# A change to a kernel

A Trainium2 kernel in raw Bass. Each change is traced through the code before it is run; then its result is given, and at the end why.

## The inputs

The reference program's inputs, by name, type and shape:

~~~text
L0_attn_x: float32 [4, 512, 256]
L0_attn_W_q: float32 [256, 256]
L0_attn_W_k: float32 [256, 256]
L0_attn_W_v: float32 [256, 256]
L0_attn_W_o: float32 [256, 256]
L0_ffn_Wr: float32 [256, 12]
L0_ffn_br: float32 [12]
L0_ffn_w1: float32 [12, 256, 640]
L0_ffn_b1: float32 [12, 640]
L0_ffn_w2: float32 [12, 640, 256]
L0_ffn_b2: float32 [12, 256]
L0_ffn_Wp1: float32 [256, 128]
L0_ffn_bp1: float32 [128]
L0_ffn_Wp2: float32 [128, 1]
L0_ffn_bp2: float32 [1]
L1_attn_kv_k: float32 [32, 128, 256]
L1_attn_kv_v: float32 [32, 128, 256]
L1_attn_Wq: float32 [256, 256]
L1_attn_Wo: float32 [256, 256]
L1_ffn_gate_w: float32 [8, 256]
L1_ffn_w_gate: float32 [8, 256, 176]
L1_ffn_w_up: float32 [8, 256, 176]
L1_ffn_w_down: float32 [8, 176, 256]
L1_ffn_shgate_w: float32 [256]
L1_ffn_shw_gate: float32 [256, 352]
L1_ffn_shw_up: float32 [256, 352]
L1_ffn_shw_down: float32 [352, 256]
~~~

## The kernel

This version passes the check below. Parts that the changes do not touch are left out, as marked.

~~~python
from contextlib import ExitStack
import concourse.bass as bass
from concourse import mybir
F32 = mybir.dt.float32
F32R = mybir.dt.float32r
BF16 = mybir.dt.bfloat16
F16 = mybir.dt.float16
U32 = mybir.dt.uint32
I32 = mybir.dt.int32
ACT = mybir.ActivationFunctionType
ALU = mybir.AluOpType
X = mybir.AxisListType.X
P = 128
D = 256
KD = D // P
NB = 4
S = 512
NT = NB * S // P
TB = S // P
EPS = 1e-5
E0, TOP0, I0 = 12, 3, 640
NI = I0 // P
PAIRS = TOP0 * NT
NBLK = (TOP0 * NB * S + E0 * (P - 1)) // P
HEADS, DH = 16, 16
KEYS = 4096
NKT = KEYS // P
HG = 4
NG = HEADS // HG
PARTS = 3
QP = 2
# ... lines 32 to 36 left out
NP = HG // 2
# ... lines 38 to 44 left out
def build(nc, a, out):
    with ExitStack() as ctx:
        arrivals = ctx.enter_context(ExitStack())
        def sb(name, shape, dt=F32, stack=ctx, side=None):
            return stack.enter_context(nc.sbuf_tensor(name, shape, dt, side=side))
        def sem(name):
            return ctx.enter_context(nc.semaphore(name))
        ps = ctx.enter_context(nc.psum_tensor("banks", [P, 8, 512], F32))
        kparts = nc.dram_tensor("key_parts", [QP, D, KEYS], F32, kind="Internal").ap()
        qparts = nc.dram_tensor("query_parts", [QP, D, NB * S], F32, kind="Internal").ap()
        normed = nc.dram_tensor("normed_rows", [NB * S, D], F32, kind="Internal").ap()
        placed = nc.dram_tensor("expert_rows", [TOP0 * NB * S + NBLK * P, D], F32, kind="Internal").ap()
        x = sb("x", [P, NT, D])
        ident = sb("ident", [P, P])
        xn = sb("xn", [P, TB, D])
        xnT = sb("xnT", [P, KD, S])
        mhalf = sb("mhalf", [P, TB])
        acc = sb("acc", [P, NT, D])
        fac = sb("fac", [P, NB])
        iota_i = sb("iota_i", [P, E0], I32)
        iota = sb("iota", [P, E0])
        ones = sb("ones", [P, P])
        wp1 = sb("wp1", [P, KD, P])
        bp1, wp2, bp2 = (sb(n, [P, 1]) for n in ("bp1", "wp2", "bp2"))
        wot = sb("wot", [P, KD, D])
        wqt = sb("wqt", [P, KD, D])
        x_loaded = [sem(f"x_loaded{h}") for h in range(2)]
        setup_done, qkv_in, load_w = sem("setup_done"), sem("qkv_in"), sem("load_w")
        step = sem("vector_step")
        def sems(names):
            return [sem(n) for n in names.split()]
        def clear(*used):
            with nc.Block() as block:
                @block.gpsimd
                def _(pool):
                    for s in used[0::4]:
                        pool.sem_clear(s)
                @block.sync
                def _(sp):
                    for s in used[1::4]:
                        sp.sem_clear(s)
                @block.scalar
                def _(act):
                    for s in used[2::4]:
                        act.sem_clear(s)
                @block.vector
                def _(dve):
                    for s in used[3::4]:
                        dve.sem_clear(s)
        class Chain:
            def __init__(self, dve, n=0):
                self.dve, self.n = dve, n
            def __call__(self, ins):
                ins.then_inc(step, 1)
                self.n += 1
            def wait(self):
                self.dve.wait_ge(step, self.n)
# ... lines 102 to 115 stand in the diff
                nc.vector.bn_stats(L.stats[:, t, :], rows(t)).then_inc(L.stats_done, 1)
            dve.wait_ge(L.stats_done, TB * (n + 1))
            for t in range(TB):
                nc.vector.bn_aggr(L.meanvar[:, t, :], L.stats[:, t, :]).then_inc(L.aggr_done, 1)
            dve.wait_ge(L.aggr_done, TB * (n + 1))
            nc.vector.tensor_scalar(L.vareps[:], L.meanvar[:, :, 1], EPS, None, ALU.add).then_inc(L.var_done, 1)
        def norm_apply(dve, n, rows, L):
            dve.wait_ge(L.rstd_done, n + 1)
            if n:
                dve.wait_ge(L.turned, n)
            for t in range(TB):
                nc.vector.tensor_scalar(L.xn[:, t, :], rows(t), L.meanvar[:, t, 0:1], L.rstd[:, t:t + 1],
                                        ALU.subtract, ALU.mult).then_inc(L.norm_done, 1)
# ... lines 129 to 131 left out
        def norm_pool(pool, n, L):
            pool.wait_ge(L.var_done, n + 1)
            nc.gpsimd.tensor_tensor(L.rstd[:], L.vareps[:], mhalf[:], ALU.pow).then_inc(L.rstd_done, 1)
        def norm_scalar(act, n, L):
            act.wait_ge(L.turned, n + 1)
            for k in range(KD):
                nc.scalar.copy(L.xnT[:, k, :], ps[:, L.bank + k, :]).then_inc(L.taken, 1)
        def turn_tile(pe, n, t, L):
            pe.wait_ge(L.norm_done, TB * n + t + 1)
            for k in range(KD):
                mm = nc.tensor.transpose(ps[:, L.bank + k, t * P:(t + 1) * P], L.xn[:, t, k * P:(k + 1) * P], ident[:])
            if t == TB - 1:
                mm.then_inc(L.turned, 1)
# ... lines 145 to 151 stand in the diff
                          hit=[TOP0, nt, E0], whit=[TOP0, nt, E0])
            return [sb(n + tag, [P] + sh, U32 if n == "topi" else F32, stack) for n, sh in shapes.items()]
# ... lines 154 to 172 left out
        def choose_hits(ch, nt, ne, ntop):
# ... lines 174 to 177 left out
            ch.wait()
# ... lines 179 to 184 stand in the diff
            (z, ez, zmax, zsum, zrec, probs, top, topi, topf, dtop, etop, tsum, trec, wtop, hit, whit) = choice_buffers(l0, NT, "_0")
# ... lines 186 to 190 left out
            w2all = s0("w2all", [P, E0, NI, D])
# ... lines 192 to 205 left out
            def load_x(sp, h):
                tiles = slice(h * NT // 2, (h + 1) * NT // 2)
                sp.dma_start(x[:, tiles, :], a["x"].rearrange("(t p) d -> p t d", p=P)[:, tiles, :]).then_inc(x_loaded[h], 16)
            with nc.Block() as block:
# ... lines 210 to 241 left out
                def _(dve):
                    nc.vector.memset(ones[:], 1.0)
                    dve.wait_ge(setup_done, 3)
                    nc.vector.tensor_copy(iota[:], iota_i[:])
                    nc.vector.memset(mhalf[:], -0.5)
                    dve.wait_ge(consts_set, 4)
                    nc.vector.tensor_copy(upto[:], upto_i[:])
# ... lines 249 to 261 stand in the diff
                        self.pm = sb("pm" + tag, [P, TB, S], F32, at)
# ... lines 263 to 273 stand in the diff
                PAIRS_OF_BATCHES = NB // 2
# ... lines 275 to 277 left out
                with nc.Block() as block:
# ... lines 279 to 405 left out
                    def _(act):
                        for it in range(PAIRS_OF_BATCHES):
# ... lines 408 to 411 left out
                            for L in lanes:
                                for m in range(KD):
# ... lines 414 to 416 left out
                                    nc.scalar.activation(L.qT[:, m, :], ps[:, L.bank + 2 + m, :], ACT.Copy,
                                                         scale=scale).then_inc(L.q_taken, 1)
# ... lines 419 to 440 left out
                    def _(dve):
# ... lines 442 to 461 left out
                        for it in range(PAIRS_OF_BATCHES):
# ... lines 463 to 478 left out
                            for L in lanes:
                                for j, kb in enumerate((0, 2)):
                                    dve.wait_ge(L.pT_mm, TB * it + kb + 1)
                                    nc.vector.tensor_copy(L.pT[:, kb, :], ps[:, L.bank + kb, :]).then_inc(L.pT_dve, 1)
                                nc.vector.reciprocal(L.rrec[:], L.rsum[:]).then_inc(L.rrec_done, 1)
                            if it + 1 < PAIRS_OF_BATCHES:
                                dve.wait_ge(x_loaded[1], 16)
                                for c, L in enumerate(lanes):
                                    norm_vector(dve, it + 1, rows_of(it + 1, c), L)
                            for c, L in enumerate(lanes):
                                add_result(c, it)
                                dve.wait_ge(L.pT_mm, TB * (it + 1))
# ... lines 491 to 497 stand in the diff
                    return sb(name, shape, dt, ex)
# ... lines 499 to 503 left out
                placed_hit = se("placed_hit", [P, TOP0, NT, E0])
# ... lines 505 to 522 left out
                XG, W1R, YO = 2 * TB, 3, 3
# ... lines 524 to 528 left out
                yo = [se(f"yo{i}", [P, D]) for i in range(YO)]
                KC = 256
                NKC = KEYS // KC
# ... lines 532 to 538 stand in the diff
                owners_ready, sources_ready, targets_ready, bias_mm, bias_taken, keys_high, key_parts, keys_in, keys_out = \
                    fill_sems = ex_sems("owners_ready sources_ready targets_ready bias_mm bias_taken keys_high key_parts keys_in keys_out")
                x_turned, xT_taken, h_mm, h_taken, y_mm, y_taken = block_sems = ex_sems(
                    "x_turned xT_taken h_mm h_taken y_mm y_taken")
# ... lines 543 to 555 stand in the diff
                    return 3 * n + 2
# ... lines 557 to 569 left out
                with nc.Block() as block:
                    @block.sync
                    def _(sp):
                        cols = lambda n: slice(n * KC, (n + 1) * KC)
                        sp.wait_ge(owners_ready, 1)
                        for b in range(NBLK):
# ... lines 576 to 589 left out
                            if b in KEY_STORE:
# ... lines 591 to 594 left out
                                for s in range(QP):
# ... lines 596 to 607 stand in the diff
                            if b >= XG:
                                pool.wait_ge(x_turned, b - XG + 1)
                            nc.gpsimd.indirect_dma_start(xg[b % XG], None, normed,
                                                         bass.IndirectOffsetOnAxis(ap=source_i[:, b:b + 1], axis=0)
                                                         ).then_inc(xg_in[b % XG], 16)
                        def scatter(b):
                            pool.wait_ge(y_taken, b + 1)
                            nc.gpsimd.indirect_dma_start(placed, bass.IndirectOffsetOnAxis(ap=target_i[:, b:b + 1], axis=0),
                                                         yo[b % YO][:], None).then_inc(y_out[b % YO], 16)
# ... lines 617 to 625 left out
                    def _(pe):
# ... lines 627 to 675 left out
                        for b in range(NBLK):
# ... lines 677 to 690 left out
                            if b in BIAS_MM:
# ... lines 692 to 694 left out
                                else:
                                    pe.wait_ge(bias_taken, j)
                                for i in range(2):
                                    t = 2 * j + i
# ... lines 699 to 716 stand in the diff
                                experts = owners_of(mybir.EngineType.Activation, b)
# ... lines 718 to 740 left out
                    def _(dve):
# ... lines 742 to 852 left out
                        for b in range(NBLK):
# ... lines 854 to 856 left out
                            if b >= YO:
                                dve.wait_ge(y_out[b % YO], 16 * (b // YO))
                            nc.vector.tensor_scalar(yo[b % YO][:], ps[:, YB + b % 2, 0:D], wblock[:, b:b + 1], None, ALU.mult
                                                    ).then_inc(y_taken, 1)
                            if b in KEY_SPLIT:
# ... lines 862 to 878 stand in the diff
        gate_in, rows1_out = sems("gate_in rows1_out")
# ... lines 880 to 891 left out
        with ExitStack() as l1:
            l1_used = []
            def l1_sems(names):
                made = [l1.enter_context(nc.semaphore(n)) for n in names.split()]
                l1_used.extend(made)
                return made
            kst = [sb(f"kst{i}", [P, NP, KEYS], F32R, l1) for i in range(2)]
            qst = [sb(f"qst{i}", [P, NP, S], F32R, l1) for i in range(NB)]
            vcur = [sb(f"vcur{i}", [P, NKT, HG, VC], F32, l1) for i in range(2)]
            pring = sb("pring", [P, 2 * HG, S], F32, l1)
            osb = sb("osb", [P, S], F32, l1)
            bc = sb("bc", [P, S], F32, l1)
            sums = sb("sums", [P, HG * S // P], F32, l1)
# ... lines 905 to 911 left out
            q_loaded = l1_sems(" ".join(f"q_loaded{i}" for i in range(NB)))
            v_loaded = l1_sems("v_loaded0 v_loaded1")
# ... lines 914 to 920 stand in the diff
                    sp.dma_start(f32(kst[i][row:row + QP]).rearrange("o h c -> o (h c)").rearrange("o (n c) -> o n c", c=P),
                                 ones[0:QP, :].unsqueeze(1).to_broadcast([QP, NP * KEYS // P, P])).then_inc(done, 16)
# ... lines 923 to 931 left out
            def load_keys(sp, i, g, done, cols=slice(0, KEYS)):
                for r in range(2):
                    for s in range(SIDE):
                        src = kparts[K_PART[s]].rearrange("(q a r) c -> a r q c", a=2, r=DH)[r, :, g * NP:(g + 1) * NP, :]
                        sp.dma_start(f32(kst[i][r * HALF + s * DH:r * HALF + (s + 1) * DH, :, cols]), src[:, :, cols]).then_inc(done, 16)
# ... lines 937 to 940 left out
            ZC = 64
# ... lines 942 to 956 stand in the diff
            def load_maxima(sp, B):
# ... lines 958 to 961 left out
            NU = TB * (KEYS // 512) * (HG // 2)
            def max_unit(u, i, keys, base):
                qt, kb, hp = u // 16, (u % 16) // 2, u % 2
                for r in range(2):
                    rows = slice(r * HALF, r * HALF + ROWS)
                    mm = nc.tensor.matmul(ps[:, base + r, :], qst[i][rows, hp, qt * P:(qt + 1) * P],
                                          keys[rows, hp, kb * 512:(kb + 1) * 512], start=True, stop=True)
                return mm
# ... lines 970 to 976 stand in the diff
                dve.wait_ge(max_done, B + 1)
                nc.vector.tensor_copy(mparts[:, :, 0], mneg[:].rearrange("p (r n) -> p r n", r=2)).then_inc(high_done, 1)
            def max_low(dve, B):
                dve.wait_ge(high_done, B + 1)
                nc.vector.tensor_tensor(mparts[:, :, 1], mneg[:].rearrange("p (r n) -> p r n", r=2), f32(mparts[:, :, 0]), ALU.subtract
# ... lines 982 to 986 left out
                nc.vector.transpose(mrows[:], f32(mparts[:]).rearrange("p r s n -> p (r s n)")).then_inc(rows_ready, 1)
# ... lines 988 to 998 stand in the diff
                        if m == 0:
                            act.wait_ge(q_stored, 16 * KD * b)
                        nc.scalar.copy(qsp[:, 0, m], ps[:, 2 + m, :]).then_inc(q_split, 1)
# ... lines 1002 to 1038 stand in the diff
                        sp.wait_ge(q_stored, 16 * KD * NB)
                        for b in range(1, NB - 1):
                            sp.wait_ge(q_loaded[b], 16 * Q_DMAS)
# ... lines 1042 to 1078 stand in the diff
                            if u in PIECE:
                                b, i = PIECE[u]
                                if i < TB:
                                    turn_tile(pe, b, i, main)
                                else:
# ... lines 1084 to 1157 stand in the diff
            aT = acc[:].rearrange("p t d -> p (t d)").rearrange("p (b k s) -> p b k s", b=NB, k=KD)
            FRONTS = [[-4, -3, -1, 0, 1], [2, 3, 6, 7, 9], [11, 12, 15, 16, 18]]
# ... lines 1160 to 1176 left out
            stage_in, score_mm, exp_done, value_mm, sums_taken, unit_mm, unit_taken, sums_in, rec_done, recs_out, spread_in, out_done, packed, late_in = \
# ... lines 1178 to 1459 left out
        with ExitStack() as l3:
            def s3(name, shape, dt=F32):
                return sb(name, shape, dt, l3)
            def l3_sems(names):
                return [l3.enter_context(nc.semaphore(n)) for n in names.split()]
# ... lines 1465 to 1490 left out
            XG, YO = 8, 3
# ... lines 1492 to 1938 left out
~~~

## The check

Each version is built for the chip and then run in the instruction-level simulator with its race detector on. The run must end, and the outputs must be finite and agree with the reference within bounds. A version can fail by a data race, a semaphore race, a deadlock, NaN or inf, wrong values, a read of memory that it has not written, or a refusal by the build. The simulator fills memory that was never written with NaN and refuses most reads of bytes that still belong to an earlier tile. The race detector takes semaphore waits and drains, with what follows from them, as order. Queue order serves between TensorE's matmuls and transposes, except in the row-tile case below; on another engine it does not order a compute instruction's write after an earlier compute instruction's read, whatever the distance. It also counts as data races, when nothing orders them, two engines on one PSUM bank and 32-partition quadrant, reads included; two matmuls from different row tiles of one tiling mode into one bank and quadrant; and two Pool instructions in which different Q7 cores both read or both write the same 16 partitions, the cores being counted from each operand's start partition. A wait on an engine's compute instruction covers its earlier compute instructions. Most reads of SBUF or PSUM bytes last written under another tensor's name are refused, padding included.

## Change 1, to the kernel above

~~~diff
--- before.py
+++ after.py
@@ -102,14 +102,14 @@
         def f32(t):
             return t.bitcast(F32)
         class Lane:
-            def __init__(self, tag, bank, xn, xnT, stack):
+            def __init__(self, tag, bank, xn, xnT, stack, sem_stack):
                 self.bank, self.xn, self.xnT = bank, xn, xnT
                 self.stats = sb("stats" + tag, [P, TB, 6], F32, stack)
                 self.meanvar = sb("meanvar" + tag, [P, TB, 2], F32, stack)
                 self.vareps = sb("vareps" + tag, [P, TB], F32, stack)
                 self.rstd = sb("rstd" + tag, [P, TB], F32, stack)
                 self.stats_done, self.aggr_done, self.var_done, self.rstd_done, self.norm_done, self.turned, self.taken = self.norm_sems = (
-                    [stack.enter_context(nc.semaphore(n + tag))
+                    [sem_stack.enter_context(nc.semaphore(n + tag))
                      for n in ("ln_stats", "ln_aggr", "ln_var", "ln_rstd", "ln_norm", "ln_turned", "ln_taken")])
         def norm_stats(dve, n, rows, L):
             for t in range(TB):
@@ -145,7 +145,7 @@
         def norm_tensor(pe, n, L):
             for t in range(TB):
                 turn_tile(pe, n, t, L)
-        main = Lane("", 0, xn, xnT, ctx)
+        main = Lane("", 0, xn, xnT, ctx, ctx)
         def choice_buffers(stack, nt, tag):
             shapes = dict(z=[nt, E0], ez=[nt, E0], zmax=[nt], zsum=[nt], zrec=[nt], probs=[nt, E0], top=[nt, 8], topi=[nt, 8],
                           topf=[nt, 8], dtop=[nt, TOP0], etop=[nt, TOP0], tsum=[nt], trec=[nt], wtop=[nt, TOP0],
@@ -179,6 +179,7 @@
             for k in range(ntop):
                 ch(nc.vector.tensor_tensor(hit[:, k, 0:nt, 0:ne], iota[:, 0:ne].unsqueeze(1).to_broadcast([P, nt, ne]),
                                            topf[:, 0:nt, k:k + 1].to_broadcast([P, nt, ne]), ALU.is_equal))
+        steps = [0]
         with ExitStack() as l0:
             def s0(name, shape, dt=F32):
                 return sb(name, shape, dt, l0)
@@ -249,13 +250,14 @@
                     nc.vector.tensor_copy(token[:], token_i[:])
                     nc.vector.tensor_copy(fill[:], fill_i[:])
                     nc.vector.tensor_copy(spare[:], spare_i[:])
+            held0, held1 = ctx.enter_context(ExitStack()), ctx.enter_context(ExitStack())
             with ExitStack() as at:
                 scale = float(D) ** -0.5
                 class AttnLane(Lane):
                     def __init__(self, c):
                         tag = str(c)
                         xn_, xnT_ = (xn, xnT) if c == 0 else (sb("xn1", [P, TB, D], F32, at), sb("xnT1", [P, KD, S], F32, at))
-                        super().__init__(tag, 4 * c, xn_, xnT_, at)
+                        super().__init__(tag, 4 * c, xn_, xnT_, at, held1)
                         self.qT, self.kT = (sb(n + tag, [P, KD, S], F32, at) for n in ("qT", "kT"))
                         self.oT = self.qT
                         self.v = sb("v" + tag, [P, TB, D], F32, at)
@@ -263,11 +265,11 @@
                         self.pT = sb("pT" + tag, [P, TB, S], F32, at)
                         self.nmax, self.rsum, self.rrec = (sb(n + tag, [P, TB], F32, at) for n in ("nmax", "rsum", "rrec"))
                         self.late = Lane(tag + "late", 4 * c, self.pm[:, 0:2, :].rearrange("p a (b d) -> p (a b) d", d=D),
-                                         self.pm[:, 2:4, :], at)
+                                         self.pm[:, 2:4, :], at, held1)
                         (self.q_mm, self.k_mm, self.v_mm, self.score_mm, self.pT_mm, self.pv_mm, self.proj_mm, self.route_mm,
                          self.q_taken, self.k_taken, self.v_taken, self.nmax_done, self.p_done, self.pT_act, self.pT_dve,
                          self.o_taken, self.rrec_done, self.x_done, self.z_done, self.rows_out) = self.attn_sems = [
-                             at.enter_context(nc.semaphore(n + tag)) for n in (
+                             held1.enter_context(nc.semaphore(n + tag)) for n in (
                                  "q_mm k_mm v_mm score_mm pT_mm pv_mm proj_mm route_mm q_taken k_taken v_taken nmax_done "
                                  "p_done pT_act pT_dve o_taken rrec_done x_done z_done rows_out").split()]
                 lanes = [AttnLane(c) for c in range(2)]
@@ -491,7 +493,7 @@
                                 norm_vector(dve, it, rows_of(it, c), L.late)
                         for c in range(2):
                             take_logits0(c, PAIRS_OF_BATCHES - 1)
-                clear(*[s for L in lanes for s in L.norm_sems + L.late.norm_sems + L.attn_sems])
+                attn1_used = [s for L in lanes for s in L.norm_sems + L.late.norm_sems + L.attn_sems]
             early.close()
             with ExitStack() as ex:
                 def se(name, shape, dt=F32):
@@ -532,7 +534,7 @@
                 kf = [se(f"kf{i}", [P, KD, KC]) for i in range(2)]
                 ksp = [se(f"ksp{i}", [P, QP, KD, KC], F32R) for i in range(2)]
                 def ex_sems(names):
-                    return [ex.enter_context(nc.semaphore(n)) for n in names.split()]
+                    return [held0.enter_context(nc.semaphore(n)) for n in names.split()]
                 z_ready, ez_ready, hits_ready, rank_mm, hot_ready, list_mm, total_ready, count_mm, cw_done, cw_turned, cw_taken = \
                     route0_sems = ex_sems("z_ready ez_ready hits_ready rank_mm hot_ready list_mm total_ready count_mm cw_done "
                                        "cw_turned cw_taken")
@@ -543,13 +545,10 @@
                 xg_in = sems(" ".join(f"xg_in{i}" for i in range(XG)))
                 w1_in = ex_sems(" ".join(f"w1_in{i}" for i in range(W1R)))
                 y_out = sems(" ".join(f"y_out{i}" for i in range(YO)))
-                sums_done, = ex_sems("sums_done")
-                sums_in = ex_sems(" ".join(f"sums_in{c}" for c in range(NB)))
+                block0_used = route0_sems + fill_sems + block_sems + w1_in
                 XB, HB, YB, SB = 0, 2, 5, 7
                 HR = 3
                 GROUPS = TOP0
-                spent = w2all[:].rearrange("p e n d -> p (e n) d")
-                sums = [spent[:, c * TOP0 * TB:(c + 1) * TOP0 * TB].rearrange("p (k t) d -> p k t d", k=TOP0) for c in range(NB)]
                 def key_load(n):
                     return 3 * n + 1
                 def key_split(n):
@@ -596,12 +595,6 @@
                                     sp.dma_start(kparts[s].rearrange("(k p) c -> p k c", p=P)[:, :, cols(n)],
                                                  f32(ksp[n % 2][:, s])).then_inc(keys_out, 16)
                         sp.wait_ge(keys_out, 16 * QP * NKC)
-                        for s in range(YO):
-                            sp.wait_ge(y_out[s], 16 * len(range(s, NBLK, YO)))
-                        for c in range(NB):
-                            for k in range(TOP0):
-                                r0 = k * NB * S + c * S
-                                sp.dma_start(sums[c][:, k], placed[r0:r0 + S].rearrange("(t p) d -> p t d", p=P)).then_inc(sums_in[c], 16)
                     @block.gpsimd
                     def _(pool):
                         def gather(b):
@@ -699,18 +692,14 @@
                                     mm = nc.tensor.matmul(ps[:, SB, i * D:(i + 1) * D], cwT[:, t * P:(t + 1) * P], b2[:], start=True, stop=True)
                                 mm.then_inc(bias_mm, 1)
                             output(b, experts[b % LOADED])
-                        for c in range(NB):
-                            pe.wait_ge(sums_done, c + 1)
-                            for m in range(KD):
-                                for i in range(TB):
-                                    nc.tensor.matmul(ps[:, XB, m * NB + c:m * NB + c + 1], acc[:, TB * c + i, m * P:(m + 1) * P],
-                                                     ones[:, 0:1], start=(i == 0), stop=(i == TB - 1))
                     @block.scalar
                     def _(act):
                         act.wait_ge(z_ready, 1)
                         nc.scalar.activation(ez[:], z[:], ACT.Exp).then_inc(ez_ready, 1)
                         act.wait_ge(z_ready, 2)
                         nc.scalar.activation(etop[:], dtop[:], ACT.Exp).then_inc(ez_ready, 1)
+                        for s in attn1_used:
+                            act.sem_clear(s)
                         act.wait_ge(owners_ready, 1)
                         for b in range(NBLK):
                             if b % LOADED == 0:
@@ -862,17 +851,8 @@
                                 n = KEY_SPLIT[b]
                                 dve.wait_ge(keys_high, n + 1)
                                 tt(ksp[n % 2][:, 1], kf[n % 2][:], f32(ksp[n % 2][:, 0]), ALU.subtract).then_inc(key_parts, 1)
-                        dve.wait_ge(bias_taken, NT // 2)
-                        for c in range(NB):
-                            tiles = slice(TB * c, TB * (c + 1))
-                            dve.wait_ge(sums_in[c], 16 * TOP0)
-                            for k in range(TOP0):
-                                w = tt(acc[:, tiles, :], acc[:, tiles, :], sums[c][:, k], ALU.add)
-                                if k < TOP0 - 1:
-                                    ch(w)
-                                    ch.wait()
-                            w.then_inc(sums_done, 1)
-                clear(step, sums_done, *route0_sems, *fill_sems, *block_sems, *xg_in, *w1_in, *y_out, *sums_in)
+                        steps[0] = ch.n
+                held1.close()
         wgate = sb("wgate", [P, KD, E1 + 1])
         z1, zs1 = sb("z1", [P, NT, E1]), sb("zs1", [P, NT])
         xT1 = [xnT] + [sb(f"xT1_{b}", [P, KD, S]) for b in range(1, NB)]
@@ -914,7 +894,7 @@
             keys_in0, max_mm, max_taken = l1_sems("keys_in0 max_mm max_taken")
             rows_out, rows_in, max_done, high_done, low_done, rows_ready = l1_sems(
                 "rows_out rows_in max_done high_done low_done rows_ready")
-            q_mm, q_taken, q_split, q_left, q_stored, x_done = l1_sems("q_mm q_taken q_split q_left q_stored x_done")
+            q_mm, q_taken, q_split, q_left, q_stored = l1_sems("q_mm q_taken q_split q_left q_stored")
             def load_ones(sp, i, done):
                 for r in range(2):
                     row = r * HALF + SIDE * DH
@@ -942,15 +922,20 @@
             zeros = sb("zeros", [QP, ZC], F32, l1)
             zeros_set, = l1_sems("zeros_set")
             Q_DMAS = 2 * (SIDE + 1)
-            def load_queries(sp, i, g):
+            def load_query_parts(sp, i, g):
                 for r in range(2):
                     for s in range(SIDE):
                         src = qparts[Q_PART[s]].rearrange("(q a r) c -> a r q c", a=2, r=DH)[r, :, g * NP:(g + 1) * NP,
                                                                                             i * S:(i + 1) * S]
                         sp.dma_start(f32(qst[i][r * HALF + s * DH:r * HALF + (s + 1) * DH]), src).then_inc(q_loaded[i], 16)
+            def load_zeros(sp, i):
+                for r in range(2):
                     row = r * HALF + SIDE * DH
                     sp.dma_start(f32(qst[i][row:row + QP]).rearrange("o h s -> o (h s)").rearrange("o (n c) -> o n c", c=ZC),
                                  zeros[:].unsqueeze(1).to_broadcast([QP, NP * S // ZC, ZC])).then_inc(q_loaded[i], 16)
+            def load_queries(sp, i, g):
+                load_query_parts(sp, i, g)
+                load_zeros(sp, i)
             def store_maxima(sp, B):
                 sp.wait_ge(rows_ready, B + 1)
                 sp.dma_start(maxima.rearrange("r s (n q j) -> q (r s n) j", q=4, j=32), mrows[:]).then_inc(rows_out, 16)
@@ -970,7 +955,6 @@
             def max_reduce(u, B, base):
                 qt, kb, hp = u // 16, (u % 16) // 2, u % 2
                 return nc.vector.tensor_reduce(maxp[:, :, hp, qt, kb], ps[:, base:base + 2, :], X, ALU.max)
-            steps = [0]
             def max_total(B):
                 return nc.vector.tensor_reduce(mneg[:], maxp[:].rearrange("p r h t k -> p (r h t) k"), X, ALU.max, negate=True)
             def max_high(dve, B):
@@ -988,11 +972,40 @@
             with ExitStack() as qs:
                 qf = sb("qf", [P, KD, S], F32, qs)
                 qsp = sb("qsp", [P, QP, KD, S], F32R, qs)
-                def half_queries(m):
-                    for k in range(KD):
-                        mm = nc.tensor.matmul(ps[:, 2 + m, :], wqt[:, k, m * P:(m + 1) * P], xnT[:, k, :],
-                                              start=(k == 0), stop=(k == KD - 1))
-                    mm.then_inc(q_mm, 1)
+                rows_flat = TOP0 * TB * D
+                spare_keys = f32(kst[1][:].rearrange("p h c -> p (h c)"))
+                spare_probs = pring[:].rearrange("p n c -> p (n c)")
+                last_rows = sb("last_rows", [P, rows_flat], F32, qs)
+                sums_flat = [spare_keys[:, 0:rows_flat], spare_keys[:, rows_flat:2 * rows_flat], spare_probs[:, 0:rows_flat], last_rows[:]]
+                expert_sums = [f.rearrange("p (k t d) -> p k t d", k=TOP0, t=TB) for f in sums_flat]
+                meanvar = sb("meanvar4", [P, NT, 2], F32, qs)
+                vareps = sb("vareps4", [P, NT], F32, qs)
+                rstd = sb("rstd4", [P, NT], F32, qs)
+                pooled = sb("pooled", [P, KD, NB], F32, qs)
+                hp, gp, ephi, phi = (sb(n, [P, NB], F32, qs) for n in ("hp", "gp", "ephi", "phi"))
+                erows_in = l1_sems(" ".join(f"erows_in{c}" for c in range(NB)))
+                erows_done, rows_added, pool_add, pooled_mm, pooled_done, gp_done, phi_done, phi_mm, ephi_done, fac_done = l1_sems(
+                    "erows_done rows_added pool_add pooled_mm pooled_done gp_done phi_done phi_mm ephi_done fac_done")
+                keys_in1, = l1_sems("keys_in1")
+                FEW = KEYS // 4
+                POOLED, POOLED_BANK = {2: 2, 3: 8}, 2
+                FAC_AT = 12
+                FACTOR = {FAC_AT + d: i for i, d in enumerate((0, 4, 5, 9, 10, 11, 12, 13))}
+                LATE = {FAC_AT + 14: 2, FAC_AT + 16: 3}
+                PIECE = {u0 + i if i < TB else u1 + i - TB: (b, i) for b, u0, u1 in ((1, 6, 23), (2, 32, 38), (3, 47, 53))
+                         for i in range(TB + KD * KD)}
+                def first_unit(n):
+                    kb, qt, h = n // 8, n % 8 // 2, n % 2
+                    return 16 * qt + 2 * kb + h
+                def load_sums(sp, c):
+                    for k in range(TOP0):
+                        r0 = k * NB * S + c * S
+                        sp.dma_start(expert_sums[c][:, k], placed[r0:r0 + S].rearrange("(t p) d -> p t d", p=P)).then_inc(erows_in[c], 16)
+                def query_piece(m, k):
+                    mm = nc.tensor.matmul(ps[:, 2 + m, :], wqt[:, k, m * P:(m + 1) * P], xnT[:, k, :],
+                                          start=(k == 0), stop=(k == KD - 1))
+                    if k == KD - 1:
+                        mm.then_inc(q_mm, 1)
                 def take_queries(act, b):
                     for m in range(KD):
                         act.wait_ge(q_mm, KD * b + m + 1)
@@ -1002,37 +1015,38 @@
                         if b >= 2:
                             act.wait_ge(q_left, KD * (b - 1) + m + 1)
                         nc.scalar.copy(qf[:, m, :], ps[:, 2 + m, :]).then_inc(q_taken, 1)
-                def leave(eng, ops, b, m):
-                    eng.wait_ge(q_split, KD * b + m + 1)
-                    eng.wait_ge(q_taken, KD * (b - 1) + m + 1)
-                    ops.tensor_tensor(qsp[:, 1, m], qf[:, m], f32(qsp[:, 0, m]), ALU.subtract).then_inc(q_left, 1)
-                def store_queries(sp, b):
-                    for m in range(KD):
-                        sp.wait_ge(q_split, KD * b + m + 1)
-                        sp.wait_ge(q_left, KD * b + m + 1)
-                        sp.dma_start(qparts[:, m * P:(m + 1) * P, b * S:(b + 1) * S].rearrange("s p c -> p s c"),
-                                     f32(qsp[:, :, m, :])).then_inc(q_stored, 16)
-                        if m == 0:
-                            sp.wait_ge(q_stored, 16 * (KD * b + 1))
-                            if b < NB - 1:
-                                load_queries(sp, b, 0)
-                pooled = sb("pooled", [P, KD * NB], F32, qs)
-                hp, gp, ephi, phi = (sb(n, [P, NB], F32, qs) for n in ("hp", "gp", "ephi", "phi"))
-                phi_mm, ephi_done, fac_done, scaled = l1_sems("phi_mm ephi_done fac_done scaled")
-                keys_in1, = l1_sems("keys_in1")
-                FEW = KEYS // 4
-                STATS = {12: 2, 30: 3}
-                APPLY = {16: 2, 34: 3}
-                PIECE = {u0 + (i if i < TB else 5 + 2 * (i - TB)): (n, i) for u0, n in ((0, 1), (18, 2), (36, 3)) for i in range(TB + KD)}
+                def leave(pool, b, m):
+                    pool.wait_ge(q_split, KD * b + m + 1)
+                    pool.wait_ge(q_taken, KD * (b - 1) + m + 1)
+                    nc.gpsimd.tensor_tensor(qsp[:, 1, m], qf[:, m], f32(qsp[:, 0, m]), ALU.subtract).then_inc(q_left, 1)
+                def store_half(sp, b, m):
+                    sp.wait_ge(q_split, KD * b + m + 1)
+                    sp.wait_ge(q_left, KD * b + m + 1)
+                    sp.dma_start(qparts[:, m * P:(m + 1) * P, b * S:(b + 1) * S].rearrange("s p c -> p s c"),
+                                 f32(qsp[:, :, m, :])).then_inc(q_stored, 16)
                 with nc.Block() as block:
                     @block.sync
                     def _(sp):
+                        for s in range(YO):
+                            sp.wait_ge(y_out[s], 16 * len(range(s, NBLK, YO)))
+                        load_sums(sp, 0)
                         sp.wait_ge(zeros_set, 1)
+                        load_zeros(sp, 0)
                         load_ones(sp, 0, keys_in0)
                         load_keys(sp, 0, 0, keys_in0, slice(0, FEW))
+                        for c in range(1, NB):
+                            load_sums(sp, c)
+                        store_half(sp, 0, 0)
+                        sp.wait_ge(q_stored, 16)
+                        load_query_parts(sp, 0, 0)
                         load_keys(sp, 0, 0, keys_in1, slice(FEW, KEYS))
-                        for b in range(NB):
-                            store_queries(sp, b)
+                        store_half(sp, 0, 1)
+                        for b in range(1, NB):
+                            store_half(sp, b, 0)
+                            if b < NB - 1:
+                                sp.wait_ge(q_stored, 16 * (KD * b + 1))
+                                load_queries(sp, b, 0)
+                            store_half(sp, b, 1)
                             if b == 1:
                                 for h in range(HG):
                                     load_values(sp, 0, h)
@@ -1042,37 +1056,68 @@
                         sp.wait_ge(v_loaded[0], 16 * HG)
                     @block.gpsimd
                     def _(pool):
+                        for s in range(YO):
+                            pool.wait_ge(y_out[s], 16 * len(range(s, NBLK, YO)))
                         nc.gpsimd.memset(zeros[:], 0.0).then_inc(zeros_set, 1)
-                        norm_pool(pool, 0, main)
                         nc.gpsimd.memset(bc[:], 1.0)
                         for i in range(2):
                             nc.gpsimd.memset(vcur[i][:, :, :, DH], 1.0)
-                        pool.wait_ge(fac_done, 1)
+                        def pow_of(b):
+                            tiles = slice(TB * b, TB * (b + 1))
+                            pool.wait_ge(main.var_done, b + 1)
+                            nc.gpsimd.tensor_tensor(rstd[:, tiles], vareps[:, tiles], mhalf[:], ALU.pow).then_inc(main.rstd_done, 1)
+                        pow_of(0)
+                        for n, c in enumerate((2, 3)):
+                            tiles = slice(TB * c, TB * (c + 1))
+                            pool.wait_ge(erows_in[c], 16 * TOP0)
+                            for k in range(TOP0):
+                                pool.wait_ge(pool_add, TOP0 * n + k)
+                                w = nc.gpsimd.tensor_tensor(acc[:, tiles, :], acc[:, tiles, :], expert_sums[c][:, k], ALU.add)
+                                w.then_inc(pool_add if k < TOP0 - 1 else rows_added, 1)
                         for b in range(1, NB):
-                            tiles = slice(TB * b, TB * (b + 1))
-                            nc.gpsimd.tensor_scalar(acc[:, tiles, :], acc[:, tiles, :], fac[:, b:b + 1], None, ALU.mult).then_inc(scaled, 1)
-                            pool.wait_ge(scaled, b)
-                            nc.gpsimd.tensor_tensor(x[:, tiles, :], x[:, tiles, :], acc[:, tiles, :], ALU.add).then_inc(x_done, 1)
-                            if b == 1:
-                                norm_pool(pool, 1, main)
-                        for b in range(1, NB):
-                            if b > 1:
-                                norm_pool(pool, b, main)
+                            pow_of(b)
+                            pool.wait_ge(main.rstd_done, b + 1)
+                            pool.wait_ge(main.turned, b)
+                            for t in range(TB * b, TB * (b + 1)):
+                                nc.gpsimd.tensor_scalar(xn[:, t - TB * b, :], x[:, t, :], meanvar[:, t, 0:1], rstd[:, t:t + 1],
+                                                        ALU.subtract, ALU.mult).then_inc(main.norm_done, 1)
                             for m in range(KD):
-                                leave(pool, nc.gpsimd, b, m)
+                                leave(pool, b, m)
                     @block.tensor
                     def _(pe):
-                        pe.wait_ge(step, 1)
-                        for m in range(KD):
-                            mm = nc.tensor.matmul(ps[:, 1, 0:NB], wp1[:, m, :], pooled[:, m * NB:(m + 1) * NB],
-                                                  start=(m == 0), stop=(m == KD - 1))
-                        mm.then_inc(phi_mm, 1)
-                        pe.wait_ge(step, 3)
-                        nc.tensor.matmul(ps[:, 2, 0:NB], ones[:], gp[:], start=True, stop=True).then_inc(phi_mm, 1)
+                        def pool_tokens(c, i, bank):
+                            if c < 2:
+                                pe.wait_ge(erows_done, TB * c + i + 1)
+                            else:
+                                pe.wait_ge(rows_added, c - 1)
+                            for m in range(KD):
+                                mm = nc.tensor.matmul(ps[:, bank + m, c:c + 1], acc[:, TB * c + i, m * P:(m + 1) * P],
+                                                      ones[:, 0:1], start=(i == 0), stop=(i == TB - 1))
+                            return mm
+                        def hidden_factor(n, c0, c1, bank):
+                            pe.wait_ge(pooled_done, n + 1)
+                            for m in range(KD):
+                                mm = nc.tensor.matmul(ps[:, bank, 8:8 + c1 - c0], wp1[:, m, :], pooled[:, m, c0:c1],
+                                                      start=(m == 0), stop=(m == KD - 1))
+                            mm.then_inc(phi_mm, 1)
+                        def summed_factor(n, c0, c1, bank):
+                            pe.wait_ge(gp_done, n + 1)
+                            nc.tensor.matmul(ps[:, bank, 16:16 + c1 - c0], ones[:], gp[:, c0:c1], start=True, stop=True).then_inc(phi_mm, 1)
+                        for i in range(TB):
+                            mm = pool_tokens(0, i, 2)
+                        mm.then_inc(pooled_mm, 1)
+                        hidden_factor(0, 0, 1, 2)
+                        summed_factor(0, 0, 1, 2)
                         norm_tensor(pe, 0, main)
                         pe.wait_ge(main.taken, KD)
-                        half_queries(0)
-                        half_queries(1)
+                        for m in range(KD):
+                            for k in range(KD):
+                                query_piece(m, k)
+                        for i in range(TB):
+                            mm = pool_tokens(1, i, 6)
+                        mm.then_inc(pooled_mm, 1)
+                        hidden_factor(1, 1, 2, 6)
+                        summed_factor(1, 1, 2, 6)
                         pe.wait_ge(keys_in0, 16 * (2 * SIDE + 2))
                         pe.wait_ge(q_loaded[0], 16 * Q_DMAS)
                         for u in range(NU):
@@ -1084,74 +1129,133 @@
                                     if i == TB:
                                         pe.wait_ge(main.taken, KD * (b + 1))
                                         if b == 1:
-                                            pe.wait_ge(q_left, KD)
+                                            pe.wait_ge(phi_done, 3)
                                         else:
                                             pe.wait_ge(q_taken, KD * (b - 1))
-                                    half_queries(i - TB)
+                                    query_piece((i - TB) // KD, (i - TB) % KD)
                             if u >= 2:
                                 pe.wait_ge(max_taken, u - 1)
-                            if u == 4:
+                            elif u == 1:
+                                pe.wait_ge(phi_done, 2)
+                            if u == 2 * KEYS // 512:
                                 pe.wait_ge(keys_in1, 16 * 2 * SIDE)
-                            max_unit(u, 0, kst[0], 4 + 2 * (u % 2)).then_inc(max_mm, 1)
+                            max_unit(first_unit(u), 0, kst[0], 4 + 2 * (u % 2)).then_inc(max_mm, 1)
+                            for c, u0 in POOLED.items():
+                                if u0 <= u < u0 + TB:
+                                    if u == u0:
+                                        pe.wait_ge(q_left, KD)
+                                    mm = pool_tokens(c, u - u0, POOLED_BANK)
+                                    if c == NB - 1 and u == u0 + TB - 1:
+                                        mm.then_inc(pooled_mm, 1)
+                            if u == FAC_AT + 2:
+                                hidden_factor(2, 2, NB, POOLED_BANK)
+                            if u == FAC_AT + 7:
+                                summed_factor(2, 2, NB, POOLED_BANK)
                     @block.scalar
                     def _(act):
-                        act.wait_ge(step, 4)
-                        nc.scalar.activation(ephi[:], phi[:], ACT.Exp, scale=-1.0).then_inc(ephi_done, 1)
-                        for b in range(NB):
+                        def exp_of(n, c0, c1):
+                            act.wait_ge(phi_done, n + 1)
+                            nc.scalar.activation(ephi[:, c0:c1], phi[:, c0:c1], ACT.Exp, scale=-1.0).then_inc(ephi_done, 1)
+                        for s in block0_used:
+                            act.sem_clear(s)
+                        exp_of(0, 0, 1)
+                        norm_scalar(act, 0, main)
+                        exp_of(1, 1, 2)
+                        norm_scalar(act, 1, main)
+                        exp_of(2, 2, NB)
+                        take_queries(act, 1)
+                        for b in range(2, NB):
                             norm_scalar(act, b, main)
-                            if b:
-                                take_queries(act, b)
+                            take_queries(act, b)
                     @block.vector
                     def _(dve):
-                        ch = Chain(dve)
-                        ch(nc.vector.tensor_scalar(pooled[:], ps[:, 0, 0:KD * NB], 1.0 / S, None, ALU.mult))
-                        dve.wait_ge(phi_mm, 1)
-                        ch(nc.vector.tensor_scalar(hp[:], ps[:, 1, 0:NB], bp1[:, 0:1], 0.0, ALU.add, ALU.max))
-                        ch.wait()
-                        ch(nc.vector.tensor_scalar(gp[:], hp[:], wp2[:, 0:1], None, ALU.mult))
-                        dve.wait_ge(phi_mm, 2)
-                        ch(nc.vector.tensor_scalar(phi[:], ps[:, 2, 0:NB], bp2[:, 0:1], None, ALU.add))
-                        dve.wait_ge(ephi_done, 1)
-                        ch(nc.vector.tensor_scalar(ephi[:], ephi[:], 1.0, None, ALU.add))
-                        ch.wait()
-                        ch(nc.vector.reciprocal(phi[:], ephi[:]))
-                        ch.wait()
-                        ch(nc.vector.tensor_scalar(fac[:], phi[:], 0.7, -0.8, ALU.is_gt, ALU.mult))
-                        ch.wait()
-                        nc.vector.tensor_scalar(fac[:], fac[:], 1.0, None, ALU.add).then_inc(fac_done, 1)
-                        dve.wait_ge(fac_done, 1)
+                        ch = Chain(dve, steps[0])
+                        def add_rows(c):
+                            tiles = slice(TB * c, TB * (c + 1))
+                            dve.wait_ge(erows_in[c], 16 * TOP0)
+                            for k in range(TOP0 - 1):
+                                ch(nc.vector.tensor_tensor(acc[:, tiles, :], acc[:, tiles, :], expert_sums[c][:, k], ALU.add))
+                                ch.wait()
+                            for i in range(TB):
+                                t = TB * c + i
+                                nc.vector.tensor_tensor(acc[:, t, :], acc[:, t, :], expert_sums[c][:, TOP0 - 1, i], ALU.add
+                                                        ).then_inc(erows_done, 1)
+                        def factor_step(i, n, c0, c1, bank):
+                            g = slice(c0, c1)
+                            if i == 0:
+                                dve.wait_ge(pooled_mm, n + 1)
+                                nc.vector.tensor_scalar(pooled[:, :, g], ps[:, bank:bank + KD, g], 1.0 / S, None, ALU.mult).then_inc(pooled_done, 1)
+                            elif i == 1:
+                                dve.wait_ge(phi_mm, 2 * n + 1)
+                                ch(nc.vector.tensor_scalar(hp[:, g], ps[:, bank, 8:8 + c1 - c0], bp1[:, 0:1], 0.0, ALU.add, ALU.max))
+                            elif i == 2:
+                                ch.wait()
+                                nc.vector.tensor_scalar(gp[:, g], hp[:, g], wp2[:, 0:1], None, ALU.mult).then_inc(gp_done, 1)
+                            elif i == 3:
+                                dve.wait_ge(phi_mm, 2 * n + 2)
+                                nc.vector.tensor_scalar(phi[:, g], ps[:, bank, 16:16 + c1 - c0], bp2[:, 0:1], None, ALU.add).then_inc(phi_done, 1)
+                            elif i == 4:
+                                dve.wait_ge(ephi_done, n + 1)
+                                ch(nc.vector.tensor_scalar(ephi[:, g], ephi[:, g], 1.0, None, ALU.add))
+                            elif i == 5:
+                                ch.wait()
+                                ch(nc.vector.reciprocal(phi[:, g], ephi[:, g]))
+                            elif i == 6:
+                                ch.wait()
+                                ch(nc.vector.tensor_scalar(fac[:, g], phi[:, g], 0.7, -0.8, ALU.is_gt, ALU.mult))
+                            else:
+                                ch.wait()
+                                nc.vector.tensor_scalar(fac[:, g], fac[:, g], 1.0, None, ALU.add).then_inc(fac_done, 1)
+                        def factors(n, c0, c1, bank):
+                            for i in range(8):
+                                factor_step(i, n, c0, c1, bank)
+                        def residual(b, n):
+                            tiles = slice(TB * b, TB * (b + 1))
+                            dve.wait_ge(fac_done, n + 1)
+                            ch(nc.vector.scalar_tensor_tensor(out=x[:, tiles, :], in0=acc[:, tiles, :], scalar=fac[:, b:b + 1],
+                                                              in1=x[:, tiles, :], op0=ALU.mult, op1=ALU.add))
+                            ch.wait()
                         def stats_of(b):
-                            norm_stats(dve, b, lambda t: x[:, TB * b + t, :], main)
-                        def apply_of(b):
-                            norm_apply(dve, b, lambda t: x[:, TB * b + t, :], main)
+                            tiles = slice(TB * b, TB * (b + 1))
+                            for t in range(TB):
+                                nc.vector.bn_stats(main.stats[:, t, :], x[:, TB * b + t, :]).then_inc(main.stats_done, 1)
+                            dve.wait_ge(main.stats_done, TB * (b + 1))
+                            for t in range(TB):
+                                nc.vector.bn_aggr(meanvar[:, TB * b + t, :], main.stats[:, t, :]).then_inc(main.aggr_done, 1)
+                            dve.wait_ge(main.aggr_done, TB * (b + 1))
+                            nc.vector.tensor_scalar(vareps[:, tiles], meanvar[:, tiles, 1], EPS, None, ALU.add).then_inc(main.var_done, 1)
+                        add_rows(0)
+                        factors(0, 0, 1, 2)
+                        residual(0, 0)
+                        stats_of(0)
+                        dve.wait_ge(main.rstd_done, 1)
                         for t in range(TB):
-                            ch(nc.vector.scalar_tensor_tensor(out=x[:, t, :], in0=acc[:, t, :], scalar=fac[:, 0:1],
-                                                              in1=x[:, t, :], op0=ALU.mult, op1=ALU.add))
-                        ch.wait()
-                        stats_of(0)
-                        apply_of(0)
+                            nc.vector.tensor_scalar(xn[:, t, :], x[:, t, :], meanvar[:, t, 0:1], rstd[:, t:t + 1],
+                                                    ALU.subtract, ALU.mult).then_inc(main.norm_done, 1)
+                        add_rows(1)
                         for m in range(KD):
                             dve.wait_ge(q_mm, m + 1)
                             nc.vector.tensor_copy(qsp[:, 0, m], ps[:, 2 + m, :]).then_inc(q_split, 1)
                             dve.wait_ge(q_split, m + 1)
                             nc.vector.tensor_tensor(qsp[:, 1, m], ps[:, 2 + m, :], f32(qsp[:, 0, m]), ALU.subtract).then_inc(q_left, 1)
-                        dve.wait_ge(x_done, 1)
+                        factors(1, 1, 2, 6)
+                        residual(1, 1)
                         stats_of(1)
-                        apply_of(1)
                         for u in range(NU):
-                            if u in STATS:
-                                dve.wait_ge(x_done, STATS[u])
-                                stats_of(STATS[u])
-                            if u in APPLY:
-                                apply_of(APPLY[u])
+                            if u in FACTOR:
+                                factor_step(FACTOR[u], 2, 2, NB, POOLED_BANK)
+                            if u in LATE:
+                                residual(LATE[u], 2)
+                                stats_of(LATE[u])
                             dve.wait_ge(max_mm, u + 1)
-                            max_reduce(u, 0, 4 + 2 * (u % 2)).then_inc(max_taken, 1)
+                            max_reduce(first_unit(u), 0, 4 + 2 * (u % 2)).then_inc(max_taken, 1)
                         dve.wait_ge(max_taken, NU)
                         max_total(0).then_inc(max_done, 1)
                         max_high(dve, 0)
                         max_low(dve, 0)
                         max_turned(dve, 0)
                         steps[0] = ch.n
+                held0.close()
             wgu = sb("wgu", [P, KD, E1, 2, H1], F32, arrivals, "right")
             wsgu = sb("wsgu", [P, KD, 2, HS1], F32, arrivals, "right")
             wsd = sb("wsd", [P, SC, D], F32, arrivals, "right")
~~~

### Trace

1. The diff, hunk by hunk.
 - `Lane` takes a `sem_stack`; `main` passes `ctx` twice.
 - `steps = [0]` moves ahead of `l0`.
 - `held0` and `held1` are opened in `ctx`; the attention lanes' semaphores go to `held1`.
 - The `clear` after attention becomes the list `attn1_used`; `ex_sems` allocates from `held0`, with `block0_used` listing its semaphores.
 - The loads of `sums`, their adds, the pooling matmuls and the final `clear` leave the expert block. Act clears `attn1_used`, DVE records `steps[0] = ch.n`, and `held1` closes.
 - `load_queries` splits into parts and zeros; `x_done` goes.
 - The query block gets `expert_sums` (views of `kst[1]` and `pring`, plus new `last_rows`), whole-run `meanvar`, `vareps` and `rstd`, semaphores `erows_in`, `erows_done`, `rows_added`, `pool_add`, `pooled_mm`, `phi_done` and others, and unit tables `FACTOR`, `LATE`, `PIECE`, `POOLED`.
 - Its five engine programs are rewritten; `held0` closes after it.

2. Clears. Is a semaphore cleared while something still waits on it? `attn1_used` is cleared by Act in the expert block, after the attention block has ended, and no printed line of the expert block names those semaphores. `block0_used` equals every printed `ex_sems` group (11 + 9 + 6 + 3) and is cleared one block later. The `l1` semaphores made before `held0.close()` are allocated while `held0` is still open, so they cannot take its numbers. Closed on the printed lines; whether layer 3 reuses `xg_in` or `y_out` is left out.

3. The step counter is no longer cleared between the expert block and the query block. `ch = Chain(dve, steps[0])` continues from the recorded count, and the old `pe.wait_ge(step, 1)` and `act.wait_ge(step, 4)` are gone. No stale value satisfies a wait here.

4. Scatters in flight at the end of the expert block. Sync no longer waits for `y_out` there, and `yo` memory may be reused. In the new block sync and Pool both begin with `wait_ge(y_out[s], 16 * len(range(s, NBLK, YO)))`; DVE begins with `erows_in[0]`, PE with `erows_done`, and Act's first non-clear waits on `phi_done`. All follow sync's waits. The read of `placed` is ordered the same way.

5. Views. `rows_flat` = 3*4*256 = 3072 elements. `kst[1]` flat has 2*4096 = 8192, enough for 6144; `pring` has 8*512 = 4096; `last_rows` has 3072. Each is written by DMA under its own name before the add. `last_rows` costs 12 KiB; the total cannot be formed because the remaining `l1` buffers are left out.

6. Sync. `load_sums(0)` leaves `erows_in[0]` at 48 = 16*3. `load_zeros(0)` gives 2 DMAs and `load_query_parts` 2*SIDE, together `Q_DMAS`. `store_half(sp, 0, 0)` needs `q_split` and `q_left` 1 from DVE, which first runs `add_rows(1)`; its rows were requested earlier. For b=1 the wait `16 * (KD * b + 1)` = 48 matches three stores; for b=2 it is 80, five stores. No cycle.

7. First group on banks 2 and 3. `pool_tokens(0, i, 2)` writes column 0 of banks 2 and 3, with `start` at i=0 only. DVE reads after `pooled_mm` 1; `hidden_factor` writes columns 8:9 of bank 2 after `pooled_done` 1; `summed_factor` writes 16:17 after `gp_done` 1, when DVE's read of column 8 has finished. The `start` flags clear bits and not data, as the Trainium skill says under PSUM. `query_piece` for batch 0 comes after `main.taken`, which follows `phi_done` 1 through `norm_done` and `turned`. Ordered.

8. Second group on banks 6 and 7. Could unit 1's matmul meet DVE's read of bank 6? `elif u == 1: pe.wait_ge(phi_done, 2)` closes it. Unit 0 writes banks 4 and 5. Later units wait for `max_taken`.

9. Key pieces. `first_unit(n)` takes kb = n//8, so n=0..15 use kb 0 and 1, the first 1024 columns. The wait for `keys_in1` stands at u = 2*4096//512 = 16. Exact.

10. Pool's row adds, run by hand: `for n, c in enumerate((2, 3))`, inner `for k in range(TOP0)`, TOP0 = 3, wait `pool_add >= TOP0 * n + k`, then `w.then_inc(pool_add if k < TOP0 - 1 else rows_added, 1)`.
 - n=0, k=0: wait 0, passes; `pool_add` becomes 1.
 - n=0, k=1: wait 1; `pool_add` becomes 2.
 - n=0, k=2: wait 2; `rows_added` becomes 1, and `pool_add` stays 2.
 - n=1, k=0: wait 3*1+0 = 3 with `pool_add` at 2.
 Does anything else raise `pool_add`? It is created in this diff by `l1_sems`, and the only increment printed is this one. Only Pool raises it, and Pool is the engine waiting. Two increments per batch against a stride of three: the wait is never met.

11. Could the semaphore start above 0, so that 3 is met? It is one of the `l1` semaphores, whose freed numbers were cleared by Act in the previous block or unused; and a wait depending on leftover counts would not be the design of the neighbouring waits. Every such new semaphore is counted from 0.

12. What follows. Pool never issues the adds of batch 3 nor `pow_of(1)`, so `rstd_done` stays 1 and `norm_done` stays 4. PE runs units 0 and 1, and at u=3 `pool_tokens(3, ...)` is not yet due (`POOLED[3]` = 8). At u=2..5 `pool_tokens(2, ...)` needs `rows_added` 1, met. At u=6 `turn_tile(pe, 1, 0, main)` waits `norm_done` 5 and stops. DVE stops at `max_mm` 7, Act at `turned` 2, sync at `store_half(sp, 1, 0)` for `q_split` 3. All five engines wait.

13. Other places, briefly. `FACTOR` runs steps at units 12 to 25 and `LATE` residuals at 26 and 28, with `turn_tile` for batch 2 from unit 32. `PIECE` ends at 56 of 64 units. These lie past the stop and show no earlier fault.

14. Weighing. The paths run before the stop are ordered by printed waits, and the operands are legal for their engines. The unmet `pool_add` wait is certain on every schedule and needs no timing. The forecast is a hang in the query block, Pool waiting for 3 with 2 delivered.

Verdict before the run: it deadlocks (chance of passing: 3 in 100).

### Result

The version deadlocked.

~~~text
DeadlockException: Deadlock detected!
simulate(): machine quiescent with 48 timeline(s) still parked — deadlock:
  core 0 I-9140: parked on SemWait { wait: SyncWait { sync_type: semaphore, id: 242, ant_name: Some("q_split"), wait_mode: sem_ge_imm, wait_value: Some(3), wait_reg: None }, receive_overhead_ns: 0 }
  core 0 I-9203: parked on SemWait { wait: SyncWait { sync_type: semaphore, id: 252, ant_name: Some("pool_add"), wait_mode: sem_ge_imm, wait_value: Some(3), wait_reg: None }, receive_overhead_ns: 35 }
  core 0 I-9336: parked on SemWait { wait: SyncWait { sync_type: semaphore, id: 110, ant_name: Some("ln_norm"), wait_mode: sem_ge_imm, wait_value: Some(5), wait_reg: None }, receive_overhead_ns: 29 }
[cut]
~~~

## Trying a fix

Step 10 found this fault: the message's `pool_add` wait for 3 is Pool's wait at n=1, k=0, where 2 is delivered. As step 12 says, `ln_norm` 5 and `q_split` 3 park behind it. The stride must equal the counted increments per batch, `TOP0 - 1`.

~~~diff
--- before.py
+++ after.py
@@ -1072,5 +1072,5 @@
                             pool.wait_ge(erows_in[c], 16 * TOP0)
                             for k in range(TOP0):
-                                pool.wait_ge(pool_add, TOP0 * n + k)
+                                pool.wait_ge(pool_add, (TOP0 - 1) * n + k)
                                 w = nc.gpsimd.tensor_tensor(acc[:, tiles, :], acc[:, tiles, :], expert_sums[c][:, k], ALU.add)
                                 w.then_inc(pool_add if k < TOP0 - 1 else rows_added, 1)
~~~

The waits become 0, 1, 2 for batch 2 and 2, 3, 4 for batch 3, each met by the adds issued before it. Every add still follows the previous add into the same tiles. No space or semaphore is added. The factor steps, late residuals and query pieces of units 6 to 63 now run for the first time and may hide another fault, though their printed waits balance. Chance of passing: 80 in 100.

The patched version passed the check.

The passing run confirms that the corrected stride clears the deadlock and that units 6 to 63 held no second fault that the check sees; the patched version was not run on a chip. The patch cures the fault and gives up no part of the change. The wait for 2 at n=1, k=0 repeats the one already passed at n=0, k=2, so it adds no order.

## Why change 1 failed

On a semaphore that only the waiting engine raises, a wait must not exceed the increments issued before it. The rule comes from the code. Before the change these adds ran on DVE, all but the last of each batch counted by `ch`, whose `wait` uses the count that each call raises, so it could not ask for more. A chip would hang too (not run): the Trainium skill's page on debugging hangs lists unsatisfiable semaphore waits as a cause.

The trace in hindsight. The trace's forecast was right, and step 10 decided it by running the Pool loop by hand into its second batch. Step 12's consequences for PE and sync agree with the message; its values for DVE (`max_mm` 7) and Act (`turned` 2) agree with the code but fall in the part cut from the message. Step 11 rested partly on a guess about the design, and on left-out lines for the semaphore numbers; the parked wait shows that leftover counts did not reach 3. The space total in step 5 was left open; the build ran as far as simulation, so space did not refuse it. The trace named no second fault, and the patched version passed without one.

To carry over. When a loop sends its last increment to another semaphore, count the increments the first one receives per outer trip and compare that with the outer stride in the wait, at the first inner trip of the second outer trip.
